# A change to a kernel

A Trainium2 kernel in raw Bass. Each change is traced through the code before it is run; then its result is given, and at the end why.

## The inputs

From the reference program:

~~~python
kernel_name = 'mk_dlrm_tower_d1_rec_r8_a581c6'
~~~

The reference program's inputs, by name, type and shape:

~~~text
r_dense_features: float32 [2048, 128]
ids: int32 [2048, 26]
tbl_0: float32 [1250, 128]
tbl_1: float32 [125000, 128]
tbl_2: float32 [12500, 128]
tbl_3: float32 [1250, 128]
tbl_4: float32 [1000, 128]
tbl_5: float32 [1250, 128]
tbl_6: float32 [1250, 128]
tbl_7: float32 [12500, 128]
tbl_8: float32 [1250, 128]
tbl_9: float32 [1000, 128]
tbl_10: float32 [1250, 128]
tbl_11: float32 [1000, 128]
tbl_12: float32 [1000, 128]
tbl_13: float32 [12500, 128]
tbl_14: float32 [1000, 128]
tbl_15: float32 [1250, 128]
tbl_16: float32 [1250, 128]
tbl_17: float32 [12500, 128]
tbl_18: float32 [12500, 128]
tbl_19: float32 [1250, 128]
tbl_20: float32 [1000, 128]
tbl_21: float32 [1000, 128]
tbl_22: float32 [1250, 128]
tbl_23: float32 [12500, 128]
tbl_24: float32 [12500, 128]
tbl_25: float32 [1000, 128]
W_top1: float32 [607, 512]
b_top1: float32 [512]
W_top2: float32 [512, 256]
b_top2: float32 [256]
W_top3: float32 [256, 1]
~~~

## The kernel

This version passes the check below.

~~~python
from contextlib import ExitStack
import concourse.bass as bass
from concourse import mybir
BATCH, DIM = 2048, 128
ROWS = (1250, 125000, 12500, 1250, 1000, 1250, 1250, 12500, 1250, 1000, 1250, 1000, 1000, 12500, 1000, 1250,
        1250, 12500, 12500, 1250, 1000, 1000, 1250, 12500, 12500, 1000)
FIELDS = len(ROWS)
SHORT = 1000
GATHERED = [f for f in range(FIELDS) if ROWS[f] != SHORT]
ONE_HOT = [f for f in range(FIELDS) if ROWS[f] == SHORT]
PARTS = 8
PART_ROWS = SHORT // PARTS
VECTORS = FIELDS + 1
TRANSPOSED = 1 + len(GATHERED)
PAIRS = VECTORS * (VECTORS - 1) // 2
DELTAS = VECTORS // 2
PAD = 32
TILE = 128
TILES = 2
CHUNK = TILES * TILE
CHUNKS = BATCH // CHUNK
QUADS = 4
GROUPS = TILE // QUADS
CHUNK_GROUPS = CHUNK // QUADS
BANK = 512
BATCH_VECTORS = BANK // TILE
BATCHES = -(-TRANSPOSED // BATCH_VECTORS)
HOT_FIELDS = BANK // CHUNK
HOT_BATCHES = -(-len(ONE_HOT) // HOT_FIELDS)
HOT_BUFFERS = 4
BANK_GROUPS = 4
STEP_GROUPS = 2 * BANK_GROUPS
STEPS = GROUPS // STEP_GROUPS
STEP_FIELDS = 2 * BANK // CHUNK
INDEX_STEPS = len(ONE_HOT) // STEP_FIELDS
HIDDEN1, HIDDEN2 = 512, 256
PAIR_TILES = 3
PAIR_ROWS = PAIRS // PAIR_TILES
KTILES = PAIR_TILES + 1
MTILES1, MTILES2 = HIDDEN1 // 128, HIDDEN2 // 128
STAGES = 4
WRAP = VECTORS + DELTAS - 1
SLOT = QUADS * CHUNK_GROUPS
SLOTS = VECTORS * WRAP + (VECTORS + 1) * (VECTORS - 1) + 1
FIRST_SLOT = VECTORS * (WRAP - DELTAS)
def batch_vectors(b):
    return range(b * BATCH_VECTORS, min((b + 1) * BATCH_VECTORS, TRANSPOSED))
def build(nc, dense, ids, tables, w1, b1, w2, b2, w3, out):
    fp32, fp32r, fp16, int32 = mybir.dt.float32, mybir.dt.float32r, mybir.dt.float16, mybir.dt.int32
    ALU, ACT = mybir.AluOpType, mybir.ActivationFunctionType
    scratch = nc.dram_tensor("scratch", (SLOTS, QUADS, CHUNK_GROUPS), fp32, kind="Internal").ap()
    with ExitStack() as ctx:
        def sb(name, shape, dt=fp32):
            return ctx.enter_context(nc.sbuf_tensor(name, shape, dt))
        def ps(name, shape):
            return ctx.enter_context(nc.psum_tensor(name, shape, fp32))
        def sem(name):
            return ctx.enter_context(nc.semaphore(name))
        identity = sb("identity", [128, 128])
        identity16 = sb("identity16", [128, 128], fp16)
        row_of_int = sb("row_of_int", [128, PARTS], int32)
        row_of = sb("row_of", [128, PARTS])
        ids_sb = sb("ids_sb", [TILE, BATCH // TILE, FIELDS], int32)
        index = [sb(f"index{t}", [TILE, FIELDS], int32) for t in range(TILES)]
        hot_ids = sb("hot_ids", [TILE, TILES, len(ONE_HOT)], fp16)
        hot_ids_all = sb("hot_ids_all", [128, len(ONE_HOT), CHUNK])
        one_hot = sb("one_hot", [PART_ROWS, HOT_BUFFERS, PARTS, CHUNK], fp32r)
        high = sb("high", [PART_ROWS, len(ONE_HOT), PARTS, DIM], fp32r)
        low = sb("low", [PART_ROWS, len(ONE_HOT), PARTS, DIM], fp32r)
        rows = [sb(f"rows{t}", [TILE, TRANSPOSED, DIM]) for t in range(TILES)]
        vectors = sb("vectors", [DIM, CHUNK, PAD])
        products = sb("products", [128, VECTORS, CHUNK_GROUPS])
        features = sb("features", [128, KTILES, CHUNK])
        w1_sb = sb("w1_sb", [128, KTILES, HIDDEN1])
        w1_again = sb("w1_again", [128, HIDDEN1])
        w2_sb = sb("w2_sb", [128, MTILES1, HIDDEN2])
        w3_sb = sb("w3_sb", [128, MTILES2])
        b1_sb = sb("b1_sb", [128, MTILES1])
        b2_sb = sb("b2_sb", [128, MTILES2])
        hidden1 = sb("hidden1", [128, MTILES1, CHUNK])
        hidden2 = sb("hidden2", [128, MTILES2, CHUNK])
        y_sb = sb("y_sb", [1, BATCH])
        stage = [sb(f"stage{n}", [128, PARTS, DIM]) for n in range(2)] + [
            x[:, :, :].rearrange("p k (h d) -> p (k h) d", d=DIM) for x in (features, hidden1)]
        moved = ps("moved", [128, 2, BANK])
        gram = ps("gram", [128, 2, 2, BANK])
        mlp = ps("mlp", [128, 2, 2, CHUNK])
        ids_loaded = sem("ids_loaded")
        dense_loaded = [sem(f"dense_loaded{t}") for t in range(TILES)]
        table_loaded = [sem(f"table_loaded{n}") for n in range(STAGES)]
        weights_loaded = sem("weights_loaded")
        constants_made = sem("constants_made")
        identity16_made = sem("identity16_made")
        index_ready = [sem(f"index_ready{t}") for t in range(TILES)]
        hot_ids_ready = sem("hot_ids_ready")
        rows_loaded = [[sem(f"rows_loaded{t}_{b}") for b in range(BATCHES)] for t in range(TILES)]
        high_made = sem("high_made")
        low_made = sem("low_made")
        rows_numbered = sem("rows_numbered")
        weights_summed = sem("weights_summed")
        dense_kept = sem("dense_kept")
        one_hot_made = sem("one_hot_made")
        batch_ready = sem("batch_ready")
        batch_kept = sem("batch_kept")
        step_ready = sem("step_ready")
        step_kept = sem("step_kept")
        scratch_written = sem("scratch_written")
        pairs_loaded = sem("pairs_loaded")
        layer_ready = sem("layer_ready")
        layer_kept = sem("layer_kept")
        out_written = sem("out_written")
        CHUNK_BATCHES = TILES * BATCHES + HOT_BATCHES
        CHUNK_STEPS = TILES * STEPS + INDEX_STEPS
        assert CHUNK_BATCHES % 2 == CHUNK_STEPS % 2 == HOT_BATCHES % 2 == INDEX_STEPS % 2 == 0
        SCRATCH_DMAS = 2 * QUADS
        WEIGHTS = 7
        LAYER = 4
        CONSTANTS = 5
        def tile_batch(t, b):
            return HOT_BATCHES + t * BATCHES + b
        def hot_batch(n):
            return HOT_BATCHES + TILES * BATCHES + n
        def tile_step(t, s, last):
            return INDEX_STEPS + t * (STEPS + (0 if last else INDEX_STEPS)) + s
        def index_step(n):
            return INDEX_STEPS + STEPS + n
        def chunks(engine, chunk):
            chunk(0, True, False)
            with engine.Fori(1, CHUNKS - 1) as c:
                chunk(c, False, False)
            chunk(CHUNKS - 1, False, True)
        block = ctx.enter_context(nc.Block())
        @block.sync
        def _(sp):
            def load_dense(at, t):
                sp.dma_start(rows[t][:, 0, :], dense[bass.ds(at, TILE), :]).then_inc(dense_loaded[t], 16)
            def load_table(n):
                sp.dma_start(stage[n % STAGES][0:PART_ROWS, :, :],
                             tables[ONE_HOT[n]].rearrange("(p k) d -> p k d", k=PARTS))\
                    .then_inc(table_loaded[n % STAGES], 16)
            sp.dma_start(ids_sb[:, :, :], ids.rearrange("(t p) f -> p t f", p=TILE)).then_inc(ids_loaded, 16)
            for n in range(STAGES):
                load_table(n)
            for t in range(TILES):
                load_dense(t * TILE, t)
            for n in range(STAGES, len(ONE_HOT)):
                sp.wait_ge(low_made, n - STAGES + 1)
                load_table(n)
            for into, source in (
                (w1_sb[0:PAIR_ROWS, 0:PAIR_TILES, :], w1[0:PAIRS, :].rearrange("(k p) n -> p k n", p=PAIR_ROWS)),
                (w1_sb[:, PAIR_TILES, :], w1[PAIRS:PAIRS + DIM, :]),
                (w1_again[:, :], w1[PAIRS + DIM:PAIRS + 2 * DIM, :]),
                (w2_sb[:, :, :], w2.rearrange("(k p) n -> p k n", p=128)),
                (w3_sb[:, :], w3),
                (b1_sb[:, :], b1),
                (b2_sb[:, :], b2),
            ):
                sp.dma_start(into, source).then_inc(weights_loaded, 16)
            def chunk(c, first, last):
                if not last:
                    for t in range(TILES):
                        at = c * CHUNK + (CHUNK + t * TILE)
                        if not first:
                            at = sp.snap(at)
                        sp.wait_ge(batch_ready, c * CHUNK_BATCHES + (tile_batch(t, 0) + 1))
                        load_dense(at, t)
                sp.wait_ge(step_kept, c * CHUNK_STEPS + (2 + tile_step(1, STEPS, last)))
                for q in range(QUADS):
                    part = slice(PAD * q, PAD * q + VECTORS)
                    for first_column, slot in ((0, VECTORS * (WRAP - VECTORS + 1)), (VECTORS - DELTAS, 0)):
                        into = bass.AP(scratch.tensor, slot * SLOT + q * CHUNK_GROUPS,
                                       [[(VECTORS + 1) * SLOT, VECTORS], [VECTORS * SLOT, VECTORS - first_column],
                                        [1, CHUNK_GROUPS]])
                        sp.dma_start(into, products[part, first_column:VECTORS, :]).then_inc(scratch_written, 16)
                sp.wait_ge(scratch_written, c * (16 * SCRATCH_DMAS) + 16 * SCRATCH_DMAS)
                sp.dma_start(features[0:PAIR_ROWS, 0:PAIR_TILES, :],
                             scratch[FIRST_SLOT:FIRST_SLOT + PAIRS, :, :]
                             .rearrange("(k p) q g -> p k (q g)", p=PAIR_ROWS)).then_inc(pairs_loaded, 16)
            chunks(sp, chunk)
            sp.wait_ge(layer_kept, LAYER * CHUNKS)
            sp.dma_start(out.rearrange("b o -> o b"), y_sb[:, :]).then_inc(out_written, 16)
            sp.wait_ge(out_written, 16)
        @block.gpsimd
        def _(pool):
            nc.gpsimd.memset(identity[:, :], 0.0).then_inc(constants_made, 1)
            nc.gpsimd.iota(row_of_int[:, :], pattern=[[1, PARTS]], base=0, channel_multiplier=PARTS)\
                .then_inc(constants_made, 1)
            nc.gpsimd.memset(vectors[:, 0:TILE, VECTORS:PAD], 0.0).then_inc(constants_made, 1)
            nc.gpsimd.memset(vectors[:, TILE:CHUNK, VECTORS:PAD], 0.0).then_inc(constants_made, 1)
            pool.wait_ge(constants_made, CONSTANTS - 1)
            nc.gpsimd.affine_select(out=identity[:, :], in_=identity[:, :], compare_op=ALU.not_equal, fill=1.0,
                                    base=0, pattern=[[-1, 128]], channel_multiplier=1).then_inc(constants_made, 1)
            def gather(t, b):
                for v in batch_vectors(b):
                    if v:
                        f = GATHERED[v - 1]
                        pool.indirect_dma_start(
                            rows[t][:, v, :], None, tables[f][:, :],
                            bass.IndirectOffsetOnAxis(ap=index[t][:, f:f + 1], axis=0),
                        ).then_inc(rows_loaded[t][b], 16)
            for t in range(TILES):
                pool.wait_ge(index_ready[t], 1)
                for b in range(BATCHES):
                    gather(t, b)
            batches = pool.alloc_register("batches")
            pool.reg_mov(batches, tile_batch(0, 0) + 1)
            with pool.Fori(1, CHUNKS) as c:
                for t in range(TILES):
                    for b in range(BATCHES):
                        count = pool.snap(batches)
                        if b == 0:
                            pool.wait_ge(index_ready[t], c + 1)
                        pool.wait_ge(batch_ready, count)
                        at_end = t == TILES - 1 and b == BATCHES - 1
                        pool.reg_add(batches, batches, 1 + (HOT_BATCHES if at_end else 0))
                        gather(t, b)
        @block.tensor
        def _(pe):
            def transpose_batch(c, t, b):
                n = tile_batch(t, b)
                batch = batch_vectors(b)
                gathers = len(batch) - (b == 0)
                pe.wait_ge(rows_loaded[t][b], c * (16 * gathers) + 16 * gathers)
                if b == 0:
                    pe.wait_ge(dense_loaded[t], c * 16 + 16)
                pe.wait_ge(batch_kept, c * CHUNK_BATCHES + (n + 1))
                for m, v in enumerate(batch):
                    last = nc.tensor.transpose(moved[:, n % 2, m * TILE:(m + 1) * TILE], rows[t][:, v, :],
                                               identity[:, :])
                last.then_inc(batch_ready, 1)
            def multiply(c, t, last_chunk):
                pe.wait_ge(batch_kept, c * CHUNK_BATCHES + (2 + tile_batch(t, BATCHES)))
                for s in range(STEPS):
                    n = tile_step(t, s, last_chunk)
                    pe.wait_ge(step_kept, c * CHUNK_STEPS + (n + 1))
                    for g in range(STEP_GROUPS):
                        at = t * TILE + (s * STEP_GROUPS + g) * QUADS
                        bank, col = divmod(g, BANK_GROUPS)
                        col *= QUADS * VECTORS
                        four = vectors[:, at:at + QUADS, :]
                        last = nc.tensor.matmul(gram[:, n % 2, bank, col:col + QUADS * VECTORS],
                                                four.rearrange("d s v -> d (s v)"), four[:, :, 0:VECTORS],
                                                start=True, stop=True)
                    last.then_inc(step_ready, 1)
            def broadcast_indices(c, n0):
                pe.wait_ge(hot_ids_ready, c + 1)
                for s in range(INDEX_STEPS):
                    n = n0 + s
                    if isinstance(c, int) and c == 0:
                        pe.wait_ge(step_kept, n + 1)
                    else:
                        pe.wait_ge(step_kept, c * CHUNK_STEPS + (n + 1 - CHUNK_STEPS))
                    for m in range(STEP_FIELDS):
                        h = s * STEP_FIELDS + m
                        bank, col = divmod(m * CHUNK, BANK)
                        for t in range(TILES):
                            last = nc.tensor.matmul(gram[:, n % 2, bank, col + t * TILE:col + (t + 1) * TILE],
                                                    hot_ids[:, t, h:h + 1].broadcast_to([TILE, 128]),
                                                    identity16[:, :], start=True, stop=True)
                    last.then_inc(step_ready, 1)
            def look_up(c, n0):
                for h in range(len(ONE_HOT)):
                    if isinstance(c, int) and c == 0:
                        kept = n0 + h // HOT_FIELDS + 1
                        pe.wait_ge(low_made, h + 1)
                    else:
                        kept = c * CHUNK_BATCHES + (n0 + h // HOT_FIELDS + 1 - CHUNK_BATCHES)
                    if h % HOT_FIELDS == 0:
                        pe.wait_ge(batch_kept, kept)
                    pe.wait_ge(one_hot_made, c * len(ONE_HOT) + (h + 1))
                    n, m = n0 + h // HOT_FIELDS, h % HOT_FIELDS
                    for part in (high, low):
                        for k in range(PARTS):
                            last = nc.tensor.matmul(moved[:, n % 2, m * CHUNK:(m + 1) * CHUNK], part[:, h, k, :],
                                                    one_hot[:, h % HOT_BUFFERS, k, :],
                                                    start=(part is high and k == 0),
                                                    stop=(part is low and k == PARTS - 1))
                    if m == HOT_FIELDS - 1:
                        last.then_inc(batch_ready, 1)
            def layers(c):
                pe.wait_ge(pairs_loaded, c * 16 + 16)
                pe.wait_ge(dense_kept, c + 1)
                for m in range(MTILES1):
                    for k in range(KTILES):
                        height = PAIR_ROWS if k < PAIR_TILES else DIM
                        last = nc.tensor.matmul(mlp[:, m // 2, m % 2, :],
                                                w1_sb[0:height, k, m * 128:(m + 1) * 128],
                                                features[0:height, k, :], start=(k == 0), stop=(k == KTILES - 1))
                    if m % 2:
                        last.then_inc(layer_ready, 1)
                pe.wait_ge(layer_kept, c * LAYER + 2)
                for m in range(MTILES2):
                    for k in range(MTILES1):
                        last = nc.tensor.matmul(mlp[:, 0, m, :], w2_sb[:, k, m * 128:(m + 1) * 128],
                                                hidden1[:, k, :], start=(k == 0), stop=(k == MTILES1 - 1))
                last.then_inc(layer_ready, 1)
                pe.wait_ge(layer_kept, c * LAYER + 3)
                for k in range(MTILES2):
                    last = nc.tensor.matmul(mlp[0:1, 1, 0, :], w3_sb[:, k:k + 1], hidden2[:, k, :],
                                            start=(k == 0), stop=(k == MTILES2 - 1))
                last.then_inc(layer_ready, 1)
            def chunk(c, first, last):
                for b in range(BATCHES):
                    transpose_batch(c, 0, b)
                multiply(c, 0, last)
                if not last:
                    broadcast_indices(c + 1, index_step(0))
                if first:
                    pe.wait_ge(weights_summed, 1)
                else:
                    layers(c - 1)
                for b in range(BATCHES):
                    transpose_batch(c, 1, b)
                multiply(c, 1, last)
                if not last:
                    look_up(c + 1, hot_batch(0))
            pe.wait_ge(identity16_made, 1)
            broadcast_indices(0, 0)
            look_up(0, 0)
            chunks(pe, chunk)
            layers(CHUNKS - 1)
        @block.vector
        def _(dve):
            def ready_index(tile, t):
                nc.vector.tensor_copy(index[t][:, :], ids_sb[:, tile, :]).then_inc(index_ready[t], 1)
            def ready_hot_ids(tiles):
                runs = []
                for h, f in enumerate(ONE_HOT):
                    if runs and ONE_HOT[runs[-1][0]] + runs[-1][1] == f:
                        runs[-1][1] += 1
                    else:
                        runs.append([h, 1])
                for h, count in runs:
                    last = nc.vector.tensor_copy(hot_ids[:, :, h:h + count],
                                                 ids_sb[:, tiles, ONE_HOT[h]:ONE_HOT[h] + count])
                last.then_inc(hot_ids_ready, 1)
            def make_one_hot(h):
                for k in range(PARTS):
                    last = nc.vector.tensor_scalar(one_hot[:, h % HOT_BUFFERS, k, :], hot_ids_all[0:PART_ROWS, h, :],
                                                   row_of[0:PART_ROWS, k:k + 1], None, ALU.is_equal)
                last.then_inc(one_hot_made, 1)
            def keep_tile(c, t):
                for b in range(BATCHES):
                    n = tile_batch(t, b)
                    batch = batch_vectors(b)
                    dve.wait_ge(batch_ready, c * CHUNK_BATCHES + (n + 1))
                    nc.vector.tensor_copy(
                        vectors[:, t * TILE:(t + 1) * TILE, batch[0]:batch[-1] + 1].rearrange("d s v -> d v s"),
                        moved[:, n % 2, 0:len(batch) * TILE].rearrange("d (v s) -> d v s", s=TILE))\
                        .then_inc(batch_kept, 1)
            def keep_hot(c, n0, j):
                n = n0 + j
                if isinstance(c, int) and c == 0:
                    dve.wait_ge(batch_ready, n + 1)
                else:
                    dve.wait_ge(batch_ready, c * CHUNK_BATCHES + (n + 1 - CHUNK_BATCHES))
                v = TRANSPOSED + j * HOT_FIELDS
                nc.vector.tensor_copy(vectors[:, :, v:v + HOT_FIELDS].rearrange("d s v -> d v s"),
                                      moved[:, n % 2, :].rearrange("d (v s) -> d v s", s=CHUNK)).then_inc(batch_kept, 1)
            def keep_lookups(c, n0):
                made = HOT_BUFFERS
                for j in range(HOT_BATCHES):
                    keep_hot(c, n0, j)
                    for _ in range(HOT_FIELDS):
                        if made < len(ONE_HOT):
                            make_one_hot(made)
                            made += 1
            def split(h):
                dve.wait_ge(high_made, h + 1)
                nc.vector.tensor_tensor(low[:, h, :, :], stage[h % STAGES][0:PART_ROWS, :, :],
                                        high[:, h, :, :].bitcast(fp32), ALU.subtract).then_inc(low_made, 1)
            dve.sem_inc(batch_kept, 2)
            dve.wait_ge(ids_loaded, 16)
            for t in range(TILES):
                ready_index(t, t)
            ready_hot_ids(slice(0, TILES))
            dve.wait_ge(constants_made, CONSTANTS)
            nc.vector.tensor_copy(row_of[:, :], row_of_int[:, :]).then_inc(rows_numbered, 1)
            nc.vector.tensor_copy(identity16[:, :], identity[:, :]).then_inc(identity16_made, 1)
            dve.wait_ge(rows_numbered, 1)
            for h in range(HOT_BUFFERS):
                split(h)
                if h % STEP_FIELDS == 0:
                    dve.wait_ge(step_kept, 2 + h // STEP_FIELDS + 1)
                make_one_hot(h)
            for h in range(HOT_BUFFERS, len(ONE_HOT)):
                split(h)
            dve.wait_ge(step_kept, 2 + INDEX_STEPS)
            keep_lookups(0, 0)
            dve.wait_ge(weights_loaded, 16 * WEIGHTS)
            nc.vector.tensor_tensor(w1_sb[:, PAIR_TILES, :], w1_sb[:, PAIR_TILES, :], w1_again[:, :], ALU.add)\
                .then_inc(weights_summed, 1)
            def chunk(c, first, last):
                if not last:
                    tile = c * TILES + TILES
                    if not first:
                        tile = dve.snap(tile)
                    ready_hot_ids(slice(tile, tile + TILES) if first else bass.ds(tile, TILES))
                keep_tile(c, 0)
                if not last:
                    ready_index(tile if first else bass.ds(tile, 1), 0)
                    dve.wait_ge(step_kept, c * CHUNK_STEPS + (2 + index_step(INDEX_STEPS)))
                    for h in range(HOT_BUFFERS):
                        make_one_hot(h)
                keep_tile(c, 1)
                if not last:
                    ready_index(tile + 1 if first else bass.ds(tile + 1, 1), 1)
                dve.wait_ge(batch_kept, c * CHUNK_BATCHES + (2 + tile_batch(1, BATCHES)))
                nc.vector.tensor_copy(features[:, PAIR_TILES, :].rearrange("d (q g) -> d q g", q=QUADS),
                                      vectors[:, :, 0].rearrange("d (g q) -> d q g", q=QUADS)).then_inc(dense_kept, 1)
                if not last:
                    keep_lookups(c + 1, hot_batch(0))
            chunks(dve, chunk)
        @block.scalar
        def _(act):
            act.sem_inc(step_kept, 2)
            def keep_indices(c, n0):
                for s in range(INDEX_STEPS):
                    n = n0 + s
                    if isinstance(c, int) and c == 0:
                        act.wait_ge(step_ready, n + 1)
                    else:
                        act.wait_ge(step_ready, c * CHUNK_STEPS + (n + 1 - CHUNK_STEPS))
                    nc.scalar.activation(
                        hot_ids_all[:, s * STEP_FIELDS:(s + 1) * STEP_FIELDS, :].rearrange("p f s -> p (f s)"),
                        gram[:, n % 2, :, :].rearrange("p b x -> p (b x)"), ACT.Copy).then_inc(step_kept, 1)
            def keep_products(c, t, last_chunk):
                for s in range(STEPS):
                    n = tile_step(t, s, last_chunk)
                    first = t * GROUPS + s * STEP_GROUPS
                    act.wait_ge(step_ready, c * CHUNK_STEPS + (n + 1))
                    for q in range(QUADS):
                        part = slice(PAD * q, PAD * (q + 1))
                        same = gram[part, n % 2, :, 0:BANK_GROUPS * QUADS * VECTORS]\
                            .rearrange("p b (g x) -> p b g x", g=BANK_GROUPS)[:, :, :, q * VECTORS:(q + 1) * VECTORS]
                        into = products[part, ::-1, first:first + STEP_GROUPS].rearrange("p j (b g) -> p b g j", b=2)
                        last = nc.scalar.activation(into, same, ACT.Copy)
                    last.then_inc(step_kept, 1)
            def keep_layers(c, at):
                for half in range(2):
                    act.wait_ge(layer_ready, c * LAYER + (half + 1))
                    for m in range(2 * half, 2 * half + 2):
                        last = nc.scalar.activation(hidden1[:, m, :], mlp[:, half, m % 2, :], ACT.Relu,
                                                    bias=b1_sb[:, m:m + 1])
                    last.then_inc(layer_kept, 1)
                act.wait_ge(layer_ready, c * LAYER + 3)
                for m in range(MTILES2):
                    last = nc.scalar.activation(hidden2[:, m, :], mlp[:, 0, m, :], ACT.Relu, bias=b2_sb[:, m:m + 1])
                last.then_inc(layer_kept, 1)
                act.wait_ge(layer_ready, c * LAYER + 4)
                nc.scalar.activation(
                    y_sb[:, bass.ds(at, CHUNK)].rearrange("o (g q) -> o q g", q=QUADS),
                    mlp[0:1, 1, 0, :].rearrange("o (q g) -> o q g", q=QUADS), ACT.Copy).then_inc(layer_kept, 1)
            def chunk(c, first, last):
                if not first:
                    act.wait_ge(scratch_written, c * (16 * SCRATCH_DMAS))
                keep_products(c, 0, last)
                if not last:
                    keep_indices(c + 1, index_step(0))
                if not first:
                    keep_layers(c - 1, c * CHUNK - CHUNK)
                keep_products(c, 1, last)
            keep_indices(0, 0)
            for h in range(len(ONE_HOT)):
                act.wait_ge(table_loaded[h % STAGES], 16 * (h // STAGES + 1))
                nc.scalar.activation(high[:, h, :, :], stage[h % STAGES][0:PART_ROWS, :, :], ACT.Copy)\
                    .then_inc(high_made, 1)
            act.wait_ge(weights_loaded, 16 * WEIGHTS)
            chunks(act, chunk)
            keep_layers(CHUNKS - 1, (CHUNKS - 1) * CHUNK)
def _w1_order():
    at = {}
    for a in range(VECTORS):
        for b in range(a + 1, VECTORS):
            at[a, b] = DIM + len(at)
    reference = [0] + [f + 1 for f in GATHERED + ONE_HOT]
    order = []
    for delta in range(DELTAS, 0, -1):
        for i in range(VECTORS):
            a, b = reference[i], reference[(i + delta) % VECTORS]
            order.append(at[min(a, b), max(a, b)])
    return order + list(range(DIM)) + list(range(DIM + PAIRS, DIM + PAIRS + DIM))
def kernel(**inputs):
    import numpy as _np
    import concourse.bacc as _bacc
    from concourse import mybir as _mybir
    from concourse.bass_utils import run_bass_kernel_spmd as _run
    nc = _bacc.Bacc("TRN2", target_bir_lowering=False, num_devices=1)
    arrays = {}
    def declare(name, a):
        arrays[f"in_{name}_dram"] = _np.ascontiguousarray(a)
        return nc.dram_tensor(f"in_{name}_dram", a.shape, _mybir.dt.from_np(a.dtype), kind="ExternalInput").ap()
    dense = declare("dense", inputs["r_dense_features"])
    ids = declare("ids", inputs["ids"])
    tables = [declare(f"tbl_{f}", inputs[f"tbl_{f}"]) for f in range(FIELDS)]
    w1 = declare("w1", _np.asarray(inputs["W_top1"])[_w1_order()])
    def columns(name):
        return declare(name, _np.asarray(inputs[name]).reshape(-1, 128).T)
    rest = [columns("b_top1"), declare("W_top2", inputs["W_top2"]), columns("b_top2"), columns("W_top3")]
    out = nc.dram_tensor("out_0_dram", (BATCH, 1), _mybir.dt.float32, kind="ExternalOutput").ap()
    build(nc, dense, ids, tables, w1, *rest, out)
    r = _run(nc, [arrays], core_ids=[0])
    return r.results[0]["out_0_dram"]
~~~

## The check

Each version is built for the chip and then run in the instruction-level simulator with its race detector on. The run must end, and the outputs must be finite and agree with the reference within bounds. A version can fail by a data race, a semaphore race, a deadlock, NaN or inf, wrong values, a read of memory that it has not written, or a refusal by the build. The simulator fills memory that was never written with NaN and refuses most reads of bytes that still belong to an earlier tile.

## Change 1, to the kernel above

~~~diff
--- before.py
+++ after.py
@@ -27,6 +27,7 @@
 BATCHES = -(-TRANSPOSED // BATCH_VECTORS)
 HOT_FIELDS = BANK // CHUNK
 HOT_BATCHES = -(-len(ONE_HOT) // HOT_FIELDS)
+LAYER = 5
 HOT_BUFFERS = 4
 BANK_GROUPS = 4
 STEP_GROUPS = 2 * BANK_GROUPS
@@ -38,6 +39,9 @@
 PAIR_ROWS = PAIRS // PAIR_TILES
 KTILES = PAIR_TILES + 1
 MTILES1, MTILES2 = HIDDEN1 // 128, HIDDEN2 // 128
+TILE0_AFTER = (1, 3, 4, 5, 6)
+IN_LAYERS = ((0,), (1,), (2,), (3,), (4,))
+IN_PRODUCTS = ((0,), (1, 2), (3, 4), ())
 STAGES = 4
 WRAP = VECTORS + DELTAS - 1
 SLOT = QUADS * CHUNK_GROUPS
@@ -102,6 +106,8 @@
         one_hot_made = sem("one_hot_made")
         batch_ready = sem("batch_ready")
         batch_kept = sem("batch_kept")
+        hot_ready = sem("hot_ready")
+        hot_kept = sem("hot_kept")
         step_ready = sem("step_ready")
         step_kept = sem("step_kept")
         scratch_written = sem("scratch_written")
@@ -109,21 +115,14 @@
         layer_ready = sem("layer_ready")
         layer_kept = sem("layer_kept")
         out_written = sem("out_written")
-        CHUNK_BATCHES = TILES * BATCHES + HOT_BATCHES
+        CHUNK_BATCHES = TILES * BATCHES
         CHUNK_STEPS = TILES * STEPS + INDEX_STEPS
         assert CHUNK_BATCHES % 2 == CHUNK_STEPS % 2 == HOT_BATCHES % 2 == INDEX_STEPS % 2 == 0
         SCRATCH_DMAS = 2 * QUADS
         WEIGHTS = 7
-        LAYER = 4
         CONSTANTS = 5
-        def tile_batch(t, b):
-            return HOT_BATCHES + t * BATCHES + b
-        def hot_batch(n):
-            return HOT_BATCHES + TILES * BATCHES + n
         def tile_step(t, s, last):
-            return INDEX_STEPS + t * (STEPS + (0 if last else INDEX_STEPS)) + s
-        def index_step(n):
-            return INDEX_STEPS + STEPS + n
+            return (1 if last else 2) * INDEX_STEPS + t * STEPS + s
         def chunks(engine, chunk):
             chunk(0, True, False)
             with engine.Fori(1, CHUNKS - 1) as c:
@@ -157,12 +156,14 @@
             ):
                 sp.dma_start(into, source).then_inc(weights_loaded, 16)
             def chunk(c, first, last):
+                if not first:
+                    sp.wait_ge(pairs_loaded, c * 16)
                 if not last:
                     for t in range(TILES):
                         at = c * CHUNK + (CHUNK + t * TILE)
                         if not first:
                             at = sp.snap(at)
-                        sp.wait_ge(batch_ready, c * CHUNK_BATCHES + (tile_batch(t, 0) + 1))
+                        sp.wait_ge(batch_ready, c * CHUNK_BATCHES + (t * BATCHES + 1))
                         load_dense(at, t)
                 sp.wait_ge(step_kept, c * CHUNK_STEPS + (2 + tile_step(1, STEPS, last)))
                 for q in range(QUADS):
@@ -172,6 +173,8 @@
                                        [[(VECTORS + 1) * SLOT, VECTORS], [VECTORS * SLOT, VECTORS - first_column],
                                         [1, CHUNK_GROUPS]])
                         sp.dma_start(into, products[part, first_column:VECTORS, :]).then_inc(scratch_written, 16)
+                if not first:
+                    sp.wait_ge(layer_ready, c * LAYER + (2 - LAYER))
                 sp.wait_ge(scratch_written, c * (16 * SCRATCH_DMAS) + 16 * SCRATCH_DMAS)
                 sp.dma_start(features[0:PAIR_ROWS, 0:PAIR_TILES, :],
                              scratch[FIRST_SLOT:FIRST_SLOT + PAIRS, :, :]
@@ -203,7 +206,7 @@
                 for b in range(BATCHES):
                     gather(t, b)
             batches = pool.alloc_register("batches")
-            pool.reg_mov(batches, tile_batch(0, 0) + 1)
+            pool.reg_mov(batches, 1)
             with pool.Fori(1, CHUNKS) as c:
                 for t in range(TILES):
                     for b in range(BATCHES):
@@ -211,13 +214,12 @@
                         if b == 0:
                             pool.wait_ge(index_ready[t], c + 1)
                         pool.wait_ge(batch_ready, count)
-                        at_end = t == TILES - 1 and b == BATCHES - 1
-                        pool.reg_add(batches, batches, 1 + (HOT_BATCHES if at_end else 0))
+                        pool.reg_add(batches, batches, 1)
                         gather(t, b)
         @block.tensor
         def _(pe):
             def transpose_batch(c, t, b):
-                n = tile_batch(t, b)
+                n = t * BATCHES + b
                 batch = batch_vectors(b)
                 gathers = len(batch) - (b == 0)
                 pe.wait_ge(rows_loaded[t][b], c * (16 * gathers) + 16 * gathers)
@@ -228,8 +230,10 @@
                     last = nc.tensor.transpose(moved[:, n % 2, m * TILE:(m + 1) * TILE], rows[t][:, v, :],
                                                identity[:, :])
                 last.then_inc(batch_ready, 1)
-            def multiply(c, t, last_chunk):
-                pe.wait_ge(batch_kept, c * CHUNK_BATCHES + (2 + tile_batch(t, BATCHES)))
+            def multiply(c, t, last_chunk, between=lambda s: None):
+                pe.wait_ge(batch_kept, c * CHUNK_BATCHES + (2 + (t + 1) * BATCHES))
+                if t == 0:
+                    pe.wait_ge(hot_kept, c * HOT_BATCHES + (2 + HOT_BATCHES))
                 for s in range(STEPS):
                     n = tile_step(t, s, last_chunk)
                     pe.wait_ge(step_kept, c * CHUNK_STEPS + (n + 1))
@@ -242,45 +246,41 @@
                                                 four.rearrange("d s v -> d (s v)"), four[:, :, 0:VECTORS],
                                                 start=True, stop=True)
                     last.then_inc(step_ready, 1)
-            def broadcast_indices(c, n0):
+                    between(s)
+            def broadcast_indices(c, step0):
                 pe.wait_ge(hot_ids_ready, c + 1)
                 for s in range(INDEX_STEPS):
-                    n = n0 + s
-                    if isinstance(c, int) and c == 0:
-                        pe.wait_ge(step_kept, n + 1)
-                    else:
-                        pe.wait_ge(step_kept, c * CHUNK_STEPS + (n + 1 - CHUNK_STEPS))
+                    n = step0 + s
+                    pe.wait_ge(step_kept, n + 1)
                     for m in range(STEP_FIELDS):
                         h = s * STEP_FIELDS + m
                         bank, col = divmod(m * CHUNK, BANK)
                         for t in range(TILES):
-                            last = nc.tensor.matmul(gram[:, n % 2, bank, col + t * TILE:col + (t + 1) * TILE],
+                            last = nc.tensor.matmul(gram[:, s % 2, bank, col + t * TILE:col + (t + 1) * TILE],
                                                     hot_ids[:, t, h:h + 1].broadcast_to([TILE, 128]),
                                                     identity16[:, :], start=True, stop=True)
                     last.then_inc(step_ready, 1)
-            def look_up(c, n0):
-                for h in range(len(ONE_HOT)):
-                    if isinstance(c, int) and c == 0:
-                        kept = n0 + h // HOT_FIELDS + 1
-                        pe.wait_ge(low_made, h + 1)
-                    else:
-                        kept = c * CHUNK_BATCHES + (n0 + h // HOT_FIELDS + 1 - CHUNK_BATCHES)
-                    if h % HOT_FIELDS == 0:
-                        pe.wait_ge(batch_kept, kept)
-                    pe.wait_ge(one_hot_made, c * len(ONE_HOT) + (h + 1))
-                    n, m = n0 + h // HOT_FIELDS, h % HOT_FIELDS
-                    for part in (high, low):
-                        for k in range(PARTS):
-                            last = nc.tensor.matmul(moved[:, n % 2, m * CHUNK:(m + 1) * CHUNK], part[:, h, k, :],
-                                                    one_hot[:, h % HOT_BUFFERS, k, :],
-                                                    start=(part is high and k == 0),
-                                                    stop=(part is low and k == PARTS - 1))
-                    if m == HOT_FIELDS - 1:
-                        last.then_inc(batch_ready, 1)
-            def layers(c):
+            def look_up(c, h, first_chunk):
+                j, m = divmod(h, HOT_FIELDS)
+                if first_chunk:
+                    pe.wait_ge(low_made, h + 1)
+                if m == 0:
+                    pe.wait_ge(hot_kept, c * HOT_BATCHES + (j + 1))
+                pe.wait_ge(one_hot_made, c * len(ONE_HOT) + (h + 1))
+                for part in (high, low):
+                    for k in range(PARTS):
+                        last = nc.tensor.matmul(mlp[:, j % 2, m, :], part[:, h, k, :],
+                                                one_hot[:, h % HOT_BUFFERS, k, :],
+                                                start=(part is high and k == 0),
+                                                stop=(part is low and k == PARTS - 1))
+                if m == HOT_FIELDS - 1:
+                    last.then_inc(hot_ready, 1)
+            def layers(c, between, lookups):
                 pe.wait_ge(pairs_loaded, c * 16 + 16)
                 pe.wait_ge(dense_kept, c + 1)
                 for m in range(MTILES1):
+                    if m % 2 == 0 and lookups is not None:
+                        pe.wait_ge(hot_kept, lookups * HOT_BATCHES + (2 + HOT_BATCHES - 1 + m // 2))
                     for k in range(KTILES):
                         height = PAIR_ROWS if k < PAIR_TILES else DIM
                         last = nc.tensor.matmul(mlp[:, m // 2, m % 2, :],
@@ -288,37 +288,44 @@
                                                 features[0:height, k, :], start=(k == 0), stop=(k == KTILES - 1))
                     if m % 2:
                         last.then_inc(layer_ready, 1)
-                pe.wait_ge(layer_kept, c * LAYER + 2)
+                    between(m)
                 for m in range(MTILES2):
                     for k in range(MTILES1):
-                        last = nc.tensor.matmul(mlp[:, 0, m, :], w2_sb[:, k, m * 128:(m + 1) * 128],
+                        if m == 0 and k % 2 == 0:
+                            pe.wait_ge(layer_kept, c * LAYER + (1 + k // 2))
+                        last = nc.tensor.matmul(mlp[:, m, 0, :], w2_sb[:, k, m * 128:(m + 1) * 128],
                                                 hidden1[:, k, :], start=(k == 0), stop=(k == MTILES1 - 1))
-                last.then_inc(layer_ready, 1)
-                pe.wait_ge(layer_kept, c * LAYER + 3)
+                    last.then_inc(layer_ready, 1)
+                between(4)
                 for k in range(MTILES2):
-                    last = nc.tensor.matmul(mlp[0:1, 1, 0, :], w3_sb[:, k:k + 1], hidden2[:, k, :],
+                    pe.wait_ge(layer_kept, c * LAYER + (3 + k))
+                    last = nc.tensor.matmul(mlp[0:1, 0, 1, :], w3_sb[:, k:k + 1], hidden2[:, k, :],
                                             start=(k == 0), stop=(k == MTILES2 - 1))
                 last.then_inc(layer_ready, 1)
             def chunk(c, first, last):
-                for b in range(BATCHES):
-                    transpose_batch(c, 0, b)
-                multiply(c, 0, last)
+                for h in range(len(ONE_HOT)):
+                    look_up(c, h, first)
+                    if h in TILE0_AFTER:
+                        transpose_batch(c, 0, TILE0_AFTER.index(h))
                 if not last:
-                    broadcast_indices(c + 1, index_step(0))
+                    broadcast_indices(c + 1, c * CHUNK_STEPS + INDEX_STEPS)
                 if first:
                     pe.wait_ge(weights_summed, 1)
+                    multiply(c, 0, last)
+                    for b in range(BATCHES):
+                        transpose_batch(c, 1, b)
+                elif not last:
+                    layers(c - 1, lambda n: [transpose_batch(c, 1, b) for b in IN_LAYERS[n]], c)
+                    multiply(c, 0, last)
                 else:
-                    layers(c - 1)
-                for b in range(BATCHES):
-                    transpose_batch(c, 1, b)
+                    multiply(c, 0, last, lambda s: [transpose_batch(c, 1, b) for b in IN_PRODUCTS[s]])
                 multiply(c, 1, last)
-                if not last:
-                    look_up(c + 1, hot_batch(0))
+                if last:
+                    layers(c - 1, lambda n: None, None)
             pe.wait_ge(identity16_made, 1)
             broadcast_indices(0, 0)
-            look_up(0, 0)
             chunks(pe, chunk)
-            layers(CHUNKS - 1)
+            layers(CHUNKS - 1, lambda n: None, None)
         @block.vector
         def _(dve):
             def ready_index(tile, t):
@@ -339,28 +346,15 @@
                     last = nc.vector.tensor_scalar(one_hot[:, h % HOT_BUFFERS, k, :], hot_ids_all[0:PART_ROWS, h, :],
                                                    row_of[0:PART_ROWS, k:k + 1], None, ALU.is_equal)
                 last.then_inc(one_hot_made, 1)
-            def keep_tile(c, t):
-                for b in range(BATCHES):
-                    n = tile_batch(t, b)
-                    batch = batch_vectors(b)
-                    dve.wait_ge(batch_ready, c * CHUNK_BATCHES + (n + 1))
-                    nc.vector.tensor_copy(
-                        vectors[:, t * TILE:(t + 1) * TILE, batch[0]:batch[-1] + 1].rearrange("d s v -> d v s"),
-                        moved[:, n % 2, 0:len(batch) * TILE].rearrange("d (v s) -> d v s", s=TILE))\
-                        .then_inc(batch_kept, 1)
-            def keep_hot(c, n0, j):
-                n = n0 + j
-                if isinstance(c, int) and c == 0:
-                    dve.wait_ge(batch_ready, n + 1)
-                else:
-                    dve.wait_ge(batch_ready, c * CHUNK_BATCHES + (n + 1 - CHUNK_BATCHES))
-                v = TRANSPOSED + j * HOT_FIELDS
-                nc.vector.tensor_copy(vectors[:, :, v:v + HOT_FIELDS].rearrange("d s v -> d v s"),
-                                      moved[:, n % 2, :].rearrange("d (v s) -> d v s", s=CHUNK)).then_inc(batch_kept, 1)
-            def keep_lookups(c, n0):
+            def keep_lookups(c, and_then):
                 made = HOT_BUFFERS
                 for j in range(HOT_BATCHES):
-                    keep_hot(c, n0, j)
+                    if j == HOT_BATCHES - 1:
+                        and_then()
+                    dve.wait_ge(hot_ready, c * HOT_BATCHES + (j + 1))
+                    v = TRANSPOSED + j * HOT_FIELDS
+                    nc.vector.tensor_copy(vectors[:, :, v:v + HOT_FIELDS].rearrange("d s v -> d v s"),
+                                          mlp[:, j % 2, :, :]).then_inc(hot_kept, 1)
                     for _ in range(HOT_FIELDS):
                         if made < len(ONE_HOT):
                             make_one_hot(made)
@@ -369,7 +363,7 @@
                 dve.wait_ge(high_made, h + 1)
                 nc.vector.tensor_tensor(low[:, h, :, :], stage[h % STAGES][0:PART_ROWS, :, :],
                                         high[:, h, :, :].bitcast(fp32), ALU.subtract).then_inc(low_made, 1)
-            dve.sem_inc(batch_kept, 2)
+            dve.sem_inc(hot_kept, 2)
             dve.wait_ge(ids_loaded, 16)
             for t in range(TILES):
                 ready_index(t, t)
@@ -386,45 +380,50 @@
             for h in range(HOT_BUFFERS, len(ONE_HOT)):
                 split(h)
             dve.wait_ge(step_kept, 2 + INDEX_STEPS)
-            keep_lookups(0, 0)
-            dve.wait_ge(weights_loaded, 16 * WEIGHTS)
-            nc.vector.tensor_tensor(w1_sb[:, PAIR_TILES, :], w1_sb[:, PAIR_TILES, :], w1_again[:, :], ALU.add)\
-                .then_inc(weights_summed, 1)
             def chunk(c, first, last):
                 if not last:
                     tile = c * TILES + TILES
                     if not first:
                         tile = dve.snap(tile)
-                    ready_hot_ids(slice(tile, tile + TILES) if first else bass.ds(tile, TILES))
-                keep_tile(c, 0)
+                    ready_hot_ids(bass.ds(tile, TILES))
+                def next_index(t):
+                    if not last:
+                        dve.wait_ge(batch_ready, c * CHUNK_BATCHES + (t + 1) * BATCHES)
+                        ready_index(bass.ds(tile + t, 1), t)
+                keep_lookups(c, lambda: next_index(0))
+                if first:
+                    dve.wait_ge(weights_loaded, 16 * WEIGHTS)
+                    nc.vector.tensor_tensor(w1_sb[:, PAIR_TILES, :], w1_sb[:, PAIR_TILES, :], w1_again[:, :],
+                                            ALU.add).then_inc(weights_summed, 1)
                 if not last:
-                    ready_index(tile if first else bass.ds(tile, 1), 0)
-                    dve.wait_ge(step_kept, c * CHUNK_STEPS + (2 + index_step(INDEX_STEPS)))
+                    dve.wait_ge(step_kept, c * CHUNK_STEPS + (2 + 2 * INDEX_STEPS))
                     for h in range(HOT_BUFFERS):
                         make_one_hot(h)
-                keep_tile(c, 1)
-                if not last:
-                    ready_index(tile + 1 if first else bass.ds(tile + 1, 1), 1)
-                dve.wait_ge(batch_kept, c * CHUNK_BATCHES + (2 + tile_batch(1, BATCHES)))
+                next_index(1)
+                if not first:
+                    dve.wait_ge(layer_ready, c * LAYER + (2 - LAYER))
+                dve.wait_ge(batch_kept, c * CHUNK_BATCHES + (2 + TILES * BATCHES))
                 nc.vector.tensor_copy(features[:, PAIR_TILES, :].rearrange("d (q g) -> d q g", q=QUADS),
                                       vectors[:, :, 0].rearrange("d (g q) -> d q g", q=QUADS)).then_inc(dense_kept, 1)
-                if not last:
-                    keep_lookups(c + 1, hot_batch(0))
             chunks(dve, chunk)
         @block.scalar
         def _(act):
+            act.sem_inc(batch_kept, 2)
             act.sem_inc(step_kept, 2)
-            def keep_indices(c, n0):
+            def keep_batch(c, t, b):
+                n = t * BATCHES + b
+                batch = batch_vectors(b)
+                act.wait_ge(batch_ready, c * CHUNK_BATCHES + (n + 1))
+                nc.scalar.activation(
+                    vectors[:, t * TILE:(t + 1) * TILE, batch[0]:batch[-1] + 1].rearrange("d s v -> d v s"),
+                    moved[:, n % 2, 0:len(batch) * TILE].rearrange("d (v s) -> d v s", s=TILE), ACT.Copy)                    .then_inc(batch_kept, 1)
+            def keep_indices(step0):
                 for s in range(INDEX_STEPS):
-                    n = n0 + s
-                    if isinstance(c, int) and c == 0:
-                        act.wait_ge(step_ready, n + 1)
-                    else:
-                        act.wait_ge(step_ready, c * CHUNK_STEPS + (n + 1 - CHUNK_STEPS))
+                    act.wait_ge(step_ready, step0 + (s + 1))
                     nc.scalar.activation(
                         hot_ids_all[:, s * STEP_FIELDS:(s + 1) * STEP_FIELDS, :].rearrange("p f s -> p (f s)"),
-                        gram[:, n % 2, :, :].rearrange("p b x -> p (b x)"), ACT.Copy).then_inc(step_kept, 1)
-            def keep_products(c, t, last_chunk):
+                        gram[:, s % 2, :, :].rearrange("p b x -> p (b x)"), ACT.Copy).then_inc(step_kept, 1)
+            def keep_products(c, t, last_chunk, between=lambda s: None):
                 for s in range(STEPS):
                     n = tile_step(t, s, last_chunk)
                     first = t * GROUPS + s * STEP_GROUPS
@@ -436,35 +435,49 @@
                         into = products[part, ::-1, first:first + STEP_GROUPS].rearrange("p j (b g) -> p b g j", b=2)
                         last = nc.scalar.activation(into, same, ACT.Copy)
                     last.then_inc(step_kept, 1)
-            def keep_layers(c, at):
+                    between(s)
+            def keep_layers(c, at, between=lambda n: None):
+                between(0)
                 for half in range(2):
                     act.wait_ge(layer_ready, c * LAYER + (half + 1))
                     for m in range(2 * half, 2 * half + 2):
                         last = nc.scalar.activation(hidden1[:, m, :], mlp[:, half, m % 2, :], ACT.Relu,
                                                     bias=b1_sb[:, m:m + 1])
                     last.then_inc(layer_kept, 1)
-                act.wait_ge(layer_ready, c * LAYER + 3)
+                    if half == 0:
+                        between(1)
+                        between(2)
+                between(3)
                 for m in range(MTILES2):
-                    last = nc.scalar.activation(hidden2[:, m, :], mlp[:, 0, m, :], ACT.Relu, bias=b2_sb[:, m:m + 1])
-                last.then_inc(layer_kept, 1)
-                act.wait_ge(layer_ready, c * LAYER + 4)
+                    act.wait_ge(layer_ready, c * LAYER + (3 + m))
+                    nc.scalar.activation(hidden2[:, m, :], mlp[:, m, 0, :], ACT.Relu, bias=b2_sb[:, m:m + 1])                        .then_inc(layer_kept, 1)
+                between(4)
+                act.wait_ge(layer_ready, c * LAYER + 5)
                 nc.scalar.activation(
                     y_sb[:, bass.ds(at, CHUNK)].rearrange("o (g q) -> o q g", q=QUADS),
-                    mlp[0:1, 1, 0, :].rearrange("o (q g) -> o q g", q=QUADS), ACT.Copy).then_inc(layer_kept, 1)
+                    mlp[0:1, 0, 1, :].rearrange("o (q g) -> o q g", q=QUADS), ACT.Copy).then_inc(layer_kept, 1)
             def chunk(c, first, last):
                 if not first:
+                    act.wait_ge(dense_kept, c)
+                for b in range(BATCHES):
+                    keep_batch(c, 0, b)
+                if not last:
+                    keep_indices(c * CHUNK_STEPS + INDEX_STEPS)
+                if not (first or last):
+                    keep_layers(c - 1, c * CHUNK - CHUNK, lambda n: [keep_batch(c, 1, b) for b in IN_LAYERS[n]])
+                if not first:
                     act.wait_ge(scratch_written, c * (16 * SCRATCH_DMAS))
-                keep_products(c, 0, last)
-                if not last:
-                    keep_indices(c + 1, index_step(0))
-                if not first:
+                keep_products(c, 0, last, lambda s: [keep_batch(c, 1, b) for b in IN_PRODUCTS[s] if last])
+                if first:
+                    for b in range(BATCHES):
+                        keep_batch(c, 1, b)
+                keep_products(c, 1, last)
+                if last:
                     keep_layers(c - 1, c * CHUNK - CHUNK)
-                keep_products(c, 1, last)
-            keep_indices(0, 0)
+            keep_indices(0)
             for h in range(len(ONE_HOT)):
                 act.wait_ge(table_loaded[h % STAGES], 16 * (h // STAGES + 1))
-                nc.scalar.activation(high[:, h, :, :], stage[h % STAGES][0:PART_ROWS, :, :], ACT.Copy)\
-                    .then_inc(high_made, 1)
+                nc.scalar.activation(high[:, h, :, :], stage[h % STAGES][0:PART_ROWS, :, :], ACT.Copy)                    .then_inc(high_made, 1)
             act.wait_ge(weights_loaded, 16 * WEIGHTS)
             chunks(act, chunk)
             keep_layers(CHUNKS - 1, (CHUNKS - 1) * CHUNK)
~~~

### Trace

1. Diff in order:
   - LAYER becomes 5. TILE0_AFTER, IN_LAYERS and IN_PRODUCTS place transposes.
   - New semaphores hot_ready and hot_kept; CHUNK_BATCHES drops to TILES*BATCHES; step numbering changes.
   - SP: new waits on pairs_loaded and layer_ready; dense reload counts change.
   - Pool: the counter starts at 1 and steps by 1.
   - PE: look_up targets `mlp` instead of `moved`; layers interleave transposes, and layers 2 and 3 change banks; the chunk order changes, with layers(c-1) last in the final chunk.
   - DVE: keeps lookups from `mlp`; tile batches move to ACT.
   - ACT: keep_batch, keep_indices and keep_layers are reordered.

2. Constants: ONE_HOT has 8 fields, TRANSPOSED is 19, BATCHES 5, HOT_BATCHES 4, STEPS 4, INDEX_STEPS 2, CHUNKS 8. CHUNK_BATCHES = 10 and CHUNK_STEPS = 2*4+2 = 10. Initial index steps are 0,1. Chunk 0 has index steps 2,3 and products 4..11; chunk 1 has 12,13 and 14..21; chunk 7 (last) has 72..79. There is no gap. `step_kept` starts at 2, so waiting for n+1 means step n-2 is kept. The index buffer `s % 2` equals n%2, because step0 is even.

3. Do the gathers overwrite live rows? The Pool count for chunk 1, t0, b0 is 1, and for chunk c it is 10(c-1)+5t+b+1. PE increments `batch_ready` in that order in all three chunk forms. `ready_index(..., t)` waits for 10c+5(t+1), so every gather using index[t] has landed and been transposed. SP waits for 10c+5t+1 before dense. These agree.

4. One-hot buffers: DVE makes h=4,5 after hot_ready 4c+1 and h=6,7 after 4c+2, when the readers of buffers 0..3 are finished. The next chunk's h=0..3 come after 4c+4. Could ACT overwrite `hot_ids_all` while DVE reads it for h=4..7? PE broadcasts only after look_up h=7, which waited for one_hot_made 8c+8, and ACT waits for that broadcast. `hot_ids` is rewritten by DVE after the prior chunk's index steps were kept (10(c-1)+6). Both are ordered.

5. Deadlock in the middle chunk: DVE's `next_index(0)` precedes hot batch 3 and needs batch_ready 10c+5, the transpose after h=6. That look_up needs hot_kept 4c+4, meaning j=0,1 kept, which DVE has done. In the layers, PE runs T0, ready1, T1, T2, ready2, T3, ready3, ready4, T4, ready5. ACT runs B0, kept1, B1, B2, kept2, B3, kept3, kept4, B4. T2 (n=7) needs 10c+8, so B0; T3 needs B1, after kept1; T4 needs B2. No cycle forms.

6. First chunk: PE broadcasts indices before waiting on weights_summed. DVE adds the weights after its lookups, and ACT enters its chunk after weights_loaded. Last chunk: IN_PRODUCTS puts (0), (1,2), (3,4) on both PE and ACT. T1 (n=6) needs n=4 kept; T2 needs n=5, which ACT keeps after step 0. Progress holds.

7. `vectors` writes by ACT: chunk c begins with `act.wait_ge(dense_kept, c)`, covering DVE's read of column 0. Batch_ready follows the previous multiply on PE. DVE's `features` write waits for layer_ready 5c-3, which is both halves of layer 1 of c-1. SP's pair load waits for the same value, and `pairs_loaded` c*16 protects scratch before it is rewritten. These close.

8. `mlp` has two banks: each `mlp[:, x]` is 2*256 fp32, 2 KiB. Lookup pair j uses bank j%2, with the two groups run in turn. Starting the second group clears bits in the whole bank but keeps data, per the Trainium skill's PSUM page, so the first finished sum survives. Layer 1 waits for hot_kept 4c+5 for bank 0 and 4c+6 for bank 1, so j=2 and j=3 have been read.

9. Layers 2 and 3: bank 0 is rewritten after layer_kept 5c+1 and bank 1 after 5c+2. Layer 3 writes `mlp[0:1, 0, 1, :]` after kept 5c+3, while ACT may read bank 1. No conflict arises inside one call.

10. ACT's final read is `mlp[0:1, 0, 1, :]` into `y_sb`, after layer_ready 5c+5. What holds the next PE writer of bank 0? In middle chunk c, PE proceeds to multiply, whose third step waits for step_kept 10c+7. That count comes from ACT's products, queued after the y activation; the PSUM page states ScalarE's queue is strict FIFO. The next look_up is therefore behind the read.

11. At the end the order differs. In chunk 7, PE runs multiply(7,0), multiply(7,1), `layers(c - 1, lambda n: None, None)` and immediately `layers(CHUNKS - 1, lambda n: None, None)`. After layers(6), layer_ready is 35, and ACT then reads bank 0 for y. layers(7) begins with these waits:
   - pairs_loaded 128: SP issued that DMA after layer_ready 7*5-3 = 32, scratch_written and step_kept 82. None includes layer_kept 35.
   - dense_kept 8: DVE waited for layer_ready 32 and batch_kept 82, both before the y read.
   - hot_kept: skipped, because lookups is None.

   The first layer_kept wait is at layer 2, value 36, after layer 1 has written both halves of bank 0.

12. Thus the layers(7) m=0 write to `mlp[:, 0, 0, :]` shares bank and quadrant with ACT's y read of layers(6), and m=1 writes the very bytes `mlp[:, 0, 1, :]`. Does any indirect edge exist? ACT has only keep_layers(6) and keep_layers(7) left; its last step_kept increment came before both. PE's last wait on ACT was layer_kept 34, for hidden2. None exists. The old order ran layers(c-1) before multiply(c,1), whose step_kept waits covered this read; the move removed them.

13. The remaining new operands are legal: ACT and DVE read PSUM and write SBUF, and shapes match at [128,2,256].

14. Weighing: the counts and progress close everywhere, so a hang is unlikely. The one fault found is the unordered bank-0 access between PE's layers(7) and ACT's y read of layers(6). The DMA delay may separate them in time but does not order them. A race report on `mlp` is the forecast.

Verdict before the run: it fails with a data race (chance of passing: 12 in 100).

### Result

The version failed with a data race.

~~~text
PsumBankConflict: PSUM bank conflict (core 0): PE WRITE(mlp) and the earlier Activation READ(mlp) both use PSUM bank 6, partitions 0-31, and nothing orders them: the earlier instruction is Activation instruction #409 and engine PE is only synchronized with Activation instructions through #408.
Prior Instruction I-2192 : ACT Activation wait:S[layer_ready]>=35 out=[dt.float32@y_sb_set+1536:[[2048, 1], [1, 4], [4, 64]]] in=[dt.float32@mlp_set+256:[[1024, 1], [1, 256]], 0, 1, 0] func=ActivationFunctionType.Copy  update:S[layer_kept]++1
Current Instruction I-1498 :  PE Matmult wait:S[dense_kept]>=8 out=[dt.float32@mlp_set:[[1024, 128], [1, 256]]] in=[dt.float32@features_set:[[1024, 117], [1, 256]], dt.float32@w1_sb_set:[[2048, 117], [1, 128]]] start_tensor_calc=True stop_tensor_calc=False tile_size=(128, 128) tile_position=(0, 0) 
~~~

## Trying a fix

Steps 11 and 12 found this fault: Activation #409 is the y read of layers(6) after layer_ready 35, and the PE Matmult after dense_kept 8 opens layers(7) in bank 6. The repair can make PE wait for layer_kept 35 first; only the final call lacks an order after the previous y read.

~~~diff
--- before.py
+++ after.py
@@ -326,4 +326,5 @@
             broadcast_indices(0, 0)
             chunks(pe, chunk)
+            pe.wait_ge(layer_kept, LAYER * (CHUNKS - 1))
             layers(CHUNKS - 1, lambda n: None, None)
         @block.vector
~~~

Count 35 is posted by the y activation itself, so both layer 1 writes into bank 0 come after its read. That activation needs only layer_ready 35, which PE posts at the end of layers(6), so no cycle arises. Middle chunks keep their step_kept ordering. Bank 1 is already covered by layer_kept 34. The remaining work repeats the usual layer counts up to 40, so a hidden second fault is unlikely. Chance of passing: 93 in 100.

The patched version passed the check.

The pass confirms that waiting for count 35 orders the y read before layer 1 of the final call, without a deadlock, though the patched version was not run on a chip. The patch cures the fault. It gives up only the overlap of that read with the start of layers(7), and every move of the change stays. Putting `layers(6)` back before `multiply(7, 1)`, on PE and ACT alike, would also serve, but would undo that move.

## Why change 1 failed

The rule comes from the message and the PSUM page: accesses by two engines to one bank and quadrant must be ordered, by a wait of their own or through a chain of others. Before the change, the third step of `multiply(c, 1, last)` waited on a product that ACT had queued after y, and this protected the bank. On a chip the page measures collisions as an error with wrong reads, and the m = 1 matmul could overwrite y's bytes. Whether the accesses overlap there was not run.

The trace in hindsight. The forecast of a race on `mlp` was right. Steps 11 and 12 decided it, and their numbers 32, 34, 35, 36, 82 and 128 hold when recounted. The result bears out step 14's doubt that the DMA delay orders the pair. The patched version adds one wait and passes, which supports the closures of steps 3 to 10 in the simulator. The trace named no second fault, and none showed.

To carry over. When a call is moved so that two calls reusing one PSUM bank become adjacent, check that the second call's first write to that bank is ordered after the first call's last read of it, directly or through other waits. Waits in the work that used to stand between them may have carried that order.
